# A change to a kernel

A Trainium2 kernel in raw Bass. Each change is traced through the code before it is run; then its result is given, and at the end why.

## The inputs

From the reference program:

~~~python
kernel_name = 'mk_xattn_ffn_d1_seqx_r8_c6ff44'
~~~

The reference program's inputs, by name, type and shape:

~~~text
x: float32 [64, 64, 128]
ctx_1024: float32 [64, 64, 128]
mask_1x1xSxS2_bk1: bool [1, 1, 64, 64]
mask_BxS2_bf0: bool [64, 64]
L0_xattn_Wq: float32 [128, 128]
L0_xattn_bq: float32 [128]
L0_xattn_Wk: float32 [128, 128]
L0_xattn_bk: float32 [128]
L0_xattn_Wv: float32 [128, 128]
L0_xattn_bv: float32 [128]
L0_ffn_w1: float32 [512, 128]
L0_ffn_b1: float32 [512]
L0_ffn_w2: float32 [128, 512]
L0_ffn_b2: float32 [128]
~~~

## The kernel

This version passes the check below.

~~~python
from contextlib import ExitStack
import concourse.bass as bass
from concourse import mybir
ALU = mybir.AluOpType
ACT = mybir.ActivationFunctionType
F32 = mybir.dt.float32
F16 = mybir.dt.float16
F8 = mybir.dt.float8e4
U8 = mybir.dt.uint8
AX_X = mybir.AxisListType.X
B, S, D, H, HD = 64, 64, 128, 16, 8
FF = 4 * D
HALF = 4
GB = 2 * HALF
GT = GB * S
NG = B // GB
TERMS = 3
TR = TERMS * HD
KR = TR + 2
ROW_MAX, ROW_MASK = 2 * KR, 64
MASKED = 4096.0
MAX_SCALE = 1024.0
EPS = 1e-5
STACK_IN = 4 * 16
VC = HD + 1
def constant_rows():
    import numpy as np
    out = np.zeros((2, 128, HALF, 2, S), np.float16)
    for half in range(2):
        out[1, ROW_MAX + 2 * half:ROW_MAX + 2 * half + 2, :, half] = MAX_SCALE
        out[0, (half + 1) * KR - 1, :, half] = MASKED
        out[1, (half + 1) * KR - 1, :, half] = 2 * MASKED
        for p in range(S):
            out[0, ROW_MASK + p, :, half, p] = MASKED
            out[1, ROW_MASK + p, :, half, p] = 2 * MASKED
    return out.reshape(2, 128, 2 * HALF * S)
def xattn_ffn(nc, x, ctx_in, mask_q, mask_t, key_mask, wq, bq, wk, bk, wv, bv, w1, b1, w2, b2,
              ident, ident16, diag_rows, out):
    with ExitStack() as stack:
        def sb(name, shape, dt):
            return stack.enter_context(nc.sbuf_tensor(name, shape, dt))
        def psum(name, shape, dt):
            return stack.enter_context(nc.psum_tensor(name, shape, dt))
        def sem(name):
            return stack.enter_context(nc.semaphore(name))
        q_scratch = nc.dram_tensor("q_scratch", [NG, 2, KR, H, HALF * S], F16, kind="Internal").ap()
        k_scratch = nc.dram_tensor("k_scratch", [NG, 2, KR, H, HALF * S], F16, kind="Internal").ap()
        km_scratch = nc.dram_tensor("km_scratch", [2 * NG, HALF * S], F16, kind="Internal").ap()
        id_sb = sb("id_sb", [128, 128], F32)
        id16_sb = sb("id16_sb", [128, 128], F16)
        wq_sb, wk_sb, wv_sb = (sb(n, [128, D], F32) for n in ("wq_sb", "wk_sb", "wv_sb"))
        bq_sb, bk_sb = (sb(n, [128, 1], F32) for n in ("bq_sb", "bk_sb"))
        bv_sb = sb("bv_sb", [128, D], F32)
        w1_sb = sb("w1_sb", [128, FF], F32)
        b1_sb = sb("b1_sb", [128, 4], F32)
        w2_sb = sb("w2_sb", [128, 4, D], F32)
        w2_q = sb("w2_q", [128, 4, D], F8)
        b2_sb = sb("b2_sb", [1, D], F32)
        b2_q = sb("b2_q", [1, 4, D], F16)
        ones16 = sb("ones16", [1, 128], F16)
        diag_rows_sb = sb("diag_rows_sb", [128, 2, GT], F16)
        flat_rows = sb("flat_rows", [128, 2, S], F16)
        mask_sb = sb("mask_sb", [128, 2, S], U8)
        km_u8 = sb("km_u8", [B, S], U8)
        km16 = sb("km16", [B, S], F16)
        x_all = sb("x_all", [128, NG * HALF, D], F32)
        ctx_sb = sb("ctx_sb", [128, HALF, D], F32)
        stats = [sb(f"stats{n}", [128, HALF, 6], F32) for n in range(2)]
        mean_var = [sb(f"mean_var{n}", [128, HALF, 2], F32) for n in range(2)]
        var_eps = [sb(f"var_eps{n}", [128, HALF], F32) for n in range(2)]
        minus_half = sb("minus_half", [128, HALF], F32)
        rstd = [sb(f"rstd{n}", [128, HALF], F32) for n in range(2)]
        normed = [sb(f"normed{n}", [128, HALF, D], F32) for n in range(2)]
        ctx_t = sb("ctx_t", [128, GT], F32)
        normed_t = [sb(f"normed_t{n}", [128, GT], F32) for n in range(2)]
        q_hi, q_lo, k_hi, k_lo = (sb(n, [128, GT], F16) for n in ("q_hi", "q_lo", "k_hi", "k_lo"))
        q32, k32 = sb("q32", [128, GT], F32), sb("k32", [128, GT], F32)
        v32 = [sb(f"v32_{p}", [128, HALF, D], F32) for p in range(2)]
        v_diag = [sb(f"v_diag{p}", [128, 2, HALF, 2, H, VC], F16) for p in range(2)]
        q_flat = [sb(f"q_flat{p}", [128, H, HALF * S], F16) for p in range(2)]
        k_flat = [sb(f"k_flat{p}", [128, H, HALF * S], F16) for p in range(2)]
        q_diag = [sb(f"q_diag{p}", [128, H, HALF, 2, S], F16) for p in range(2)]
        k_diag = [sb(f"k_diag{p}", [128, H, HALF, 2, S], F16) for p in range(2)]
        row_max = sb("row_max", [128, HALF, H], F32)
        neg_max = sb("neg_max", [128, HALF, 2, H], F16)
        max_rows = sb("max_rows", [2 * H, 2, HALF, S], F16)
        p32 = sb("p32", [128, 2, 512], F32)
        p_hi = sb("p_hi", [128, 4, 512], F16)
        p_lo = sb("p_lo", [128, 4, 512], F16)
        p_sum = sb("p_sum", [128, 2, 8, 2], F32)
        p_inv = sb("p_inv", [128, 2, 8, 2], F32)
        attn_q = sb("attn_q", [128, 2, HALF, 8, HD], F32)
        attn = sb("attn", [128, HALF, 2, 8 * HD], F32)
        h_q = sb("h_q", [128, 4, GT], F8)
        ffn16 = sb("ffn16", [128, HALF, D], F16)
        ps_s1 = psum("ps_s1", [128, 2, 512], F32)
        ps_s2 = psum("ps_s2", [128, 2, 512], F32)
        ps_pv = psum("ps_pv", [128, 2, 512], F32)
        ps_a = psum("ps_a", [128, 512], F32)
        ps_c = psum("ps_c", [128, 512], F32)
        ident_in, wq_in, wk_in, wv_in, ffn_in, diag_rows_in = (
            sem("ident_in"), sem("wq_in"), sem("wk_in"), sem("wv_in"), sem("ffn_in"), sem("diag_rows_in"))
        masks_in, km_in, km_ready, km_stored, flat_rows_set, stacks_set, v_zeroed = (
            sem("masks_in"), sem("km_in"), sem("km_ready"), sem("km_stored"), sem("flat_rows_set"), sem("stacks_set"),
            sem("v_zeroed"))
        v_ones_set, ffn_ready = sem("v_ones_set"), sem("ffn_ready")
        half_set = sem("half_set")
        x_in = [sem(f"x_in{n}") for n in range(4)]
        ctx_loaded = sem("ctx_loaded")
        bn_done = [sem("bn_done0"), sem("bn_done1")]
        var_done = [sem("var_done0"), sem("var_done1")]
        mv_done = [sem("mv_done0"), sem("mv_done1")]
        rstd_done = [sem("rstd_done0"), sem("rstd_done1")]
        normed_done = [sem("normed_done0"), sem("normed_done1")]
        ctx_t_ps, ctx_t_ready = sem("ctx_t_ps"), sem("ctx_t_ready")
        normed_t_ps = [sem("normed_t_ps0"), sem("normed_t_ps1")]
        normed_t_ready = [sem("normed_t_ready0"), sem("normed_t_ready1")]
        k_ps, k32_ready, k_hi_ready, k_lo_ready = sem("k_ps"), sem("k32_ready"), sem("k_hi_ready"), sem("k_lo_ready")
        q_ps, q32_ready, q_hi_ready, q_lo_ready = sem("q_ps"), sem("q32_ready"), sem("q_hi_ready"), sem("q_lo_ready")
        v_ps, v32_ready, v_hi_ready, v_ready = sem("v_ps"), sem("v32_ready"), sem("v_hi_ready"), sem("v_ready")
        km_rows_stored = sem("km_rows_stored")
        k_stored, q_stored = sem("k_stored"), sem("q_stored")
        s1_in, s2_in = [sem("s1_in0"), sem("s1_in1")], [sem("s2_in0"), sem("s2_in1")]
        max_rows_in = sem("max_rows_in")
        s1_ps, max_done, neg_hi_done, neg_lo_done = sem("s1_ps"), sem("max_done"), sem("neg_hi_done"), sem("neg_lo_done")
        max_t_ps, max_rows_ready = sem("max_t_ps"), sem("max_rows_ready")
        s2_ps, exp_done, p_hi_done, p_lo_done = sem("s2_ps"), sem("exp_done"), sem("p_hi_done"), sem("p_lo_done")
        pv_ps, sum_done, inv_done, attn_q_done = sem("pv_ps"), sem("sum_done"), sem("inv_done"), sem("attn_q_done")
        attn_in, x1_done = sem("attn_in"), sem("x1_done")
        f1_ps, h_done, f2_ps, ffn16_done, y_done, y_out = (
            sem("f1_ps"), sem("h_done"), sem("f2_ps"), sem("ffn16_done"), sem("y_done"), sem("y_out"))
        passed_sp, passed_act, passed_pool, passed_dve = (
            sem("passed_sp"), sem("passed_act"), sem("passed_pool"), sem("passed_dve"))
        def later(i):
            return not isinstance(i, int) or i >= 0
        def stacks_loaded(g, p):
            return STACK_IN // 2 * (g - p) + STACK_IN
        def token_tiles(ap, g, half):
            rows = ap.rearrange("(n j) s d -> s n j d", j=HALF)
            return rows[:, bass.ds(2 * g + half, 1)]
        def stages(i):
            if not isinstance(i, int):
                return (True,) * 5
            return tuple(0 <= g < NG for g in (i + 2, i + 1, i, i - 1, i - 2))
        def part(t, half):
            return t[half * S:(half + 1) * S]
        block = stack.enter_context(nc.Block())
        @block.sync
        def _(sp):
            def load(dst, src, signal):
                sp.dma_start(dst, src).then_inc(signal, 16)
            def load_x(g):
                for half in range(2):
                    load(part(x_all, half)[:, g * HALF:(g + 1) * HALF].unsqueeze(1), token_tiles(x, g, half), x_in[min(g, 3)])
            def load_ctx(g):
                if later(g - 1):
                    sp.wait_ge(ctx_t_ps, g)
                    sp.sem_inc(passed_sp, 1)
                for half in range(2):
                    load(part(ctx_sb, half).unsqueeze(1), token_tiles(ctx_in, g, half), ctx_loaded)
            def store_parts(g, scratch, hi, lo, hi_ready, lo_ready, order, stored):
                sp.wait_ge(hi_ready, g + 1)
                sp.wait_ge(lo_ready, g + 1)
                for t, which in enumerate(order):
                    load(scratch[bass.ds(g, 1), :, 1 + t * HD:1 + (t + 1) * HD].rearrange("g n d h t -> (g d h) n t"),
                         (hi, lo)[which][:].rearrange("p (n t) -> p n t", n=2), stored)
            def load_flat(g, flat, scratch, signal):
                for half in range(2):
                    row = half * KR
                    load(flat[row + 1:row + KR], scratch[bass.ds(g, 1), half, 1:KR].rearrange("g p h t -> (g p) h t"), signal)
            def load_diag(g, diag, scratch, signal):
                for half in range(2):
                    row = half * KR
                    load(diag[row:row + KR - 1, :, :, half],
                         scratch[bass.ds(g, 1), half, 0:KR - 1].rearrange("g p h (j s) -> (g p) h j s", j=HALF), signal)
            def load_s1_queries(g, p):
                if later(g - 2):
                    sp.wait_ge(s1_ps, 8 * (g - 1))
                    sp.sem_inc(passed_sp, 1)
                else:
                    sp.wait_ge(stacks_set, 4 * g + 2)
                sp.wait_ge(q_stored, 48 * (g + 1))
                sp.sem_inc(passed_sp, 1)
                load_diag(g, q_diag[p], q_scratch, s1_in[p])
            def load_s1_keys(g, p):
                sp.wait_ge(k_stored, 48 * (g + 1))
                load_flat(g, k_flat[p], k_scratch, s1_in[p])
            def load_s2(g, p):
                if later(g - 2):
                    sp.wait_ge(s2_ps, 8 * (g - 1))
                else:
                    sp.wait_ge(stacks_set, 4 * g + 4)
                load_flat(g, q_flat[p], q_scratch, s2_in[p])
                load_diag(g, k_diag[p], k_scratch, s2_in[p])
            def store_k(g):
                store_parts(g, k_scratch, k_hi, k_lo, k_hi_ready, k_lo_ready, (0, 1, 0), k_stored)
            def store_q(g):
                store_parts(g, q_scratch, q_hi, q_lo, q_hi_ready, q_lo_ready, (0, 0, 1), q_stored)
            def load_max_rows(g, p):
                sp.wait_ge(max_rows_ready, g + 1)
                for half in range(2):
                    row = ROW_MAX + 2 * half
                    load(q_flat[p][row:row + 2], max_rows[:, half].rearrange("p j s -> p (j s)"), max_rows_in)
            def regroup_attention(g):
                sp.wait_ge(attn_q_done, 4 * (g + 1))
                sp.sem_inc(passed_sp, 1)
                if later(g - 1):
                    sp.wait_ge(x1_done, g)
                for head_half in range(2):
                    for half in range(2):
                        load(part(attn, half)[:, :, head_half],
                             part(attn_q, head_half)[:, half].rearrange("p j h d -> p j (h d)"), attn_in)
            def store_y(g):
                sp.wait_ge(y_done, g + 1)
                for half in range(2):
                    load(token_tiles(out, g, half),
                         x_all[half * S:(half + 1) * S, bass.ds(g * HALF, HALF), :].unsqueeze(1), y_out)
            load_x(0)
            load(id_sb[:], ident, ident_in)
            load(wq_sb[:], wq, wq_in)
            load(bq_sb[:], bq, wq_in)
            load_ctx(0)
            load(diag_rows_sb[:], diag_rows, diag_rows_in)
            load(wk_sb[:], wk, wk_in)
            load(bk_sb[:], bk, wk_in)
            load(wv_sb[:], wv, wv_in)
            load(bv_sb[:], bv.broadcast_to([128, D]), wv_in)
            sp.wait_ge(km_ready, 1)
            load(km_scratch.rearrange("n (j s) -> (n j) s", j=HALF), km16[:], km_stored)
            load_x(1)
            sp.wait_ge(km_stored, 16)
            for scratch in (q_scratch, k_scratch):
                for row in (0, KR - 1):
                    load(scratch[:, :, row].rearrange("g n h t -> (g n) h t"),
                         km_scratch.unsqueeze(1).broadcast_to([2 * NG, H, HALF * S]), km_rows_stored)
            sp.wait_ge(km_rows_stored, 64)
            def step(i, p):
                has_a, has_m, has_b, has_c1, has_c2 = stages(i)
                if has_a and not (isinstance(i, int) and i == -2):
                    load_ctx(i + 2)
                if has_c1:
                    regroup_attention(i - 1)
                if has_a:
                    store_q(i + 2)
                if has_m:
                    load_s2(i + 1, 1 - p)
                if has_a:
                    store_k(i + 2)
                if has_m:
                    load_max_rows(i + 1, 1 - p)
                if has_a:
                    load_s1_queries(i + 2, p)
                    load_s1_keys(i + 2, p)
                if has_c2:
                    store_y(i - 2)
            step(-2, 0)
            for dst, src in ((id16_sb, ident16), (w1_sb, w1), (b1_sb, b1), (w2_sb, w2), (b2_sb, b2)):
                load(dst[:], src, ffn_in)
            load_x(2)
            step(-1, 1)
            load_x(3)
            for g in range(4, NG):
                load_x(g)
            for i in range(2):
                step(i, i % 2)
            with sp.Fori(2, NG - 3, 2) as i:
                step(i, 0)
                step(i + 1, 1)
            for i in range(NG - 2, NG + 2):
                step(i, i % 2)
            sp.wait_ge(y_out, 32 * NG)
        @block.gpsimd
        def _(pool):
            nc.gpsimd.dma_start(km_u8[:], key_mask).then_inc(km_in, 16)
            nc.gpsimd.dma_start(mask_sb[ROW_MASK:128, 0], mask_q).then_inc(masks_in, 16)
            nc.gpsimd.dma_start(mask_sb[ROW_MASK:128, 1], mask_t).then_inc(masks_in, 16)
            def split_v(g, p):
                pool.wait_ge(v32_ready, g + 1)
                if later(g - 2):
                    pool.wait_ge(pv_ps, 8 * (g - 1))
                src = v32[p][:].rearrange("p j (h d) -> p j h d", h=H)
                for half in range(2):
                    pool.sem_inc(passed_pool, 1)
                    nc.gpsimd.tensor_copy(part(v_diag[p], half)[:, 0, :, half, :, 0:HD], part(src, half)).then_inc(v_hi_ready, 1)
                    pool.wait_ge(v_hi_ready, 2 * g + half + 1)
                for half in range(2):
                    pool.sem_inc(passed_pool, 1)
                    nc.gpsimd.tensor_tensor(part(v_diag[p], half)[:, 1, :, half, :, 0:HD], part(src, half),
                                            part(v_diag[p], half)[:, 0, :, half, :, 0:HD], ALU.subtract).then_inc(v_ready, 1)
                    pool.wait_ge(v_ready, 2 * g + half + 1)
            def inverse_deviation(g, n):
                pool.wait_ge(var_done[n], g + 1)
                nc.gpsimd.tensor_tensor(rstd[n][:], var_eps[n][:], minus_half[:], ALU.pow).then_inc(rstd_done[n], 1)
                pool.wait_ge(rstd_done[n], g + 1)
            nc.gpsimd.memset(minus_half[:], -0.5).then_inc(half_set, 1)
            pool.wait_ge(half_set, 1)
            def step(i, p):
                has_a, has_m, has_b, has_c1, has_c2 = stages(i)
                if has_a:
                    inverse_deviation(i + 2, 0)
                if has_a and not has_m:
                    for q in range(2):
                        nc.gpsimd.memset(v_diag[q][:].rearrange("p t j n h c -> p (t j n h c)"), 0.0).then_inc(v_zeroed, 1)
                        pool.wait_ge(v_zeroed, q + 1)
                if has_m:
                    split_v(i + 1, 1 - p)
                if has_c1:
                    inverse_deviation(i - 1, 1)
            for i in range(-2, 2):
                step(i, i % 2)
            with pool.Fori(2, NG - 3, 2) as i:
                step(i, 0)
                step(i + 1, 1)
            for i in range(NG - 2, NG + 2):
                step(i, i % 2)
        @block.scalar
        def _(act):
            def context_out(g):
                act.wait_ge(ctx_t_ps, g + 1)
                nc.scalar.copy(ctx_t[:], ps_a[:]).then_inc(ctx_t_ready, 1)
            def with_bias(g, high, high_ready, full, full_ready, low_ready, bias, product, stored):
                act.wait_ge(product, g + 1)
                if later(g - 1):
                    act.wait_ge(stored, 48 * g)
                    act.wait_ge(low_ready, g)
                nc.scalar.activation(high[:], ps_a[:], ACT.Identity, bias=bias[:, 0:1]).then_inc(high_ready, 1)
                nc.scalar.activation(full[:], ps_a[:], ACT.Identity, bias=bias[:, 0:1]).then_inc(full_ready, 1)
            def normed_out(g, n, ps):
                act.wait_ge(normed_t_ps[n], g + 1)
                nc.scalar.copy(normed_t[n][:], ps[:]).then_inc(normed_t_ready[n], 1)
            def max_rows_out(g):
                act.wait_ge(max_t_ps, g + 1)
                if later(g - 1):
                    act.wait_ge(max_rows_in, 32 * g)
                nc.scalar.copy(max_rows[:].rearrange("p n j s -> p j n s"),
                               ps_s1[0:2 * H, 0].bitcast(F16)[:, 0:GT].rearrange("p (j n s) -> p j n s", j=HALF, n=2)
                               ).then_inc(max_rows_ready, 1)
            def hidden(g, c):
                act.wait_ge(f1_ps, 4 * g + c + 1)
                act.sem_inc(passed_act, 1)
                nc.scalar.activation(h_q[:, c], ps_c[:], ACT.Relu, bias=b1_sb[:, c:c + 1], saturate=False).then_inc(h_done, 1)
            def ffn_out(g):
                act.wait_ge(f2_ps, g + 1)
                if isinstance(g, int) and g > 0:
                    act.wait_ge(y_done, g)
                nc.scalar.copy(ffn16[:].rearrange("p j d -> p (j d)"), ps_c[:]).then_inc(ffn16_done, 1)
            def exponentials(g, n):
                act.wait_ge(s2_ps, 8 * g + n + 1)
                if later(g - 1) or n >= 4:
                    act.wait_ge(pv_ps, 8 * g + n - 3)
                nc.scalar.activation(p_hi[:, n % 4], ps_s2[:, n % 2], ACT.Exp, scale=HD ** -0.5).then_inc(p_hi_done, 1)
                if later(g - 1) or n >= 2:
                    act.wait_ge(p_lo_done, 8 * g + n - 1)
                nc.scalar.activation(p32[:, n % 2], ps_s2[:, n % 2], ACT.Exp, scale=HD ** -0.5).then_inc(exp_done, 1)
            def step(i, p):
                has_a, has_m, has_b, has_c1, has_c2 = stages(i)
                for n in range(8):
                    if has_b:
                        exponentials(i, n)
                    if has_c2 and n == 0:
                        normed_out(i - 2, 1, ps_c)
                    if has_a and n == 1:
                        normed_out(i + 2, 0, ps_a)
                    if has_a and n == 2:
                        with_bias(i + 2, q_hi, q_hi_ready, q32, q32_ready, q_lo_ready, bq_sb, q_ps, q_stored)
                    if has_a and n == 3:
                        context_out(i + 2)
                    if has_a and n == 4:
                        with_bias(i + 2, k_hi, k_hi_ready, k32, k32_ready, k_lo_ready, bk_sb, k_ps, k_stored)
                    if has_c2 and 1 <= n < 5:
                        hidden(i - 2, n - 1)
                    if has_c2 and n == 6:
                        ffn_out(i - 2)
                    if has_m and n == 7:
                        max_rows_out(i + 1)
            for i in range(-2, 2):
                step(i, i % 2)
            with act.Fori(2, NG - 3, 2) as i:
                step(i, 0)
                step(i + 1, 1)
            for i in range(NG - 2, NG + 2):
                step(i, i % 2)
        @block.vector
        def _(dve):
            def norm_stats(g, n):
                if n == 0 and isinstance(g, int) and g <= 3:
                    dve.wait_ge(x_in[g], 32 if g < 3 else 32 * (NG - 3))
                if n == 1:
                    dve.wait_ge(x1_done, g + 1)
                dve.sem_inc(passed_dve, 1)
                for j in range(HALF):
                    nc.vector.bn_stats(stats[n][:, j], x_all[:, bass.ds(g * HALF + j, 1), :].rearrange("p a d -> p (a d)")).then_inc(bn_done[n], 1)
                dve.wait_ge(bn_done[n], HALF * (g + 1))
                dve.sem_inc(passed_dve, 1)
                for j in range(HALF):
                    nc.vector.bn_aggr(mean_var[n][:, j], stats[n][:, j]).then_inc(mv_done[n], 1)
                dve.wait_ge(mv_done[n], HALF * (g + 1))
                nc.vector.tensor_scalar(var_eps[n][:], mean_var[n][:, :, 1], EPS, None, ALU.add).then_inc(var_done[n], 1)
            def norm_apply(g, n):
                if n == 1 and later(g - 1):
                    dve.wait_ge(normed_t_ps[1], g)
                dve.wait_ge(rstd_done[n], g + 1)
                for j in range(HALF):
                    nc.vector.tensor_scalar(normed[n][:, j], x_all[:, bass.ds(g * HALF + j, 1), :].rearrange("p a d -> p (a d)"),
                                            mean_var[n][:, j, 0:1], rstd[n][:, j:j + 1], ALU.subtract,
                                            ALU.mult).then_inc(normed_done[n], 1)
            def low_part(g, low, ready, full, high, full_ready, stored):
                dve.wait_ge(full_ready, g + 1)
                if later(g - 1):
                    dve.wait_ge(stored, 48 * g)
                nc.vector.tensor_tensor(low[:], full[:], high[:], ALU.subtract).then_inc(ready, 1)
            def biased_v(g, p):
                dve.wait_ge(v_ps, g + 1)
                nc.vector.tensor_tensor(v32[p][:], ps_a[:].rearrange("p (j d) -> p j d", j=HALF),
                                        bv_sb[:].unsqueeze(1).broadcast_to([128, HALF, D]), ALU.add).then_inc(v32_ready, 1)
            def maxima(i, n):
                dve.wait_ge(s1_ps, 8 * i + n + 1)
                nc.vector.tensor_reduce(row_max[:, n // 2, 8 * (n % 2):8 * (n % 2) + 8],
                                        ps_s1[:, n % 2].rearrange("p (h k) -> p h k", h=8), AX_X,
                                        ALU.max).then_inc(max_done, 1)
            def negate_maxima(i):
                dve.wait_ge(max_done, 8 * (i + 1))
                if later(i - 1):
                    dve.wait_ge(max_t_ps, i)
                nc.vector.tensor_scalar(neg_max[:, :, 0], row_max[:], -1.0 / MAX_SCALE, None, ALU.mult).then_inc(neg_hi_done, 1)
                dve.wait_ge(neg_hi_done, i + 1)
                nc.vector.scalar_tensor_tensor(out=neg_max[:, :, 1], in0=row_max[:], scalar=-1.0 / MAX_SCALE,
                                               in1=neg_max[:, :, 0], op0=ALU.mult, op1=ALU.subtract).then_inc(neg_lo_done, 1)
            def low_p(i, n):
                dve.wait_ge(exp_done, 8 * i + n + 1)
                if later(i - 1) or n >= 4:
                    dve.wait_ge(pv_ps, 8 * i + n - 3)
                nc.vector.tensor_tensor(p_lo[:, n % 4], p32[:, n % 2], p_hi[:, n % 4], ALU.subtract).then_inc(p_lo_done, 1)
            def attention_out(i, pair):
                dve.wait_ge(pv_ps, 8 * i + 4 * pair + 4)
                if pair == 0 and later(i - 1):
                    dve.wait_ge(attn_in, 64 * i)
                products = ps_pv[:, :, 0:8 * 4 * VC].rearrange("p j (h n m c) -> p j h n m c", h=8, n=2, m=2)
                for head_half in range(2):
                    nc.vector.tensor_scalar(part(p_sum, head_half), part(products, head_half)[:, :, :, :, head_half, HD],
                                            1e-30, None, ALU.max).then_inc(sum_done, 1)
                dve.wait_ge(sum_done, 4 * i + 2 * pair + 2)
                nc.vector.reciprocal(p_inv[:], p_sum[:]).then_inc(inv_done, 1)
                dve.wait_ge(inv_done, 2 * i + pair + 1)
                for head_half in range(2):
                    for jj in range(2):
                        ins = nc.vector.tensor_tensor(
                            part(attn_q, head_half)[:, :, 2 * pair + jj],
                            part(products, head_half)[:, jj, :, :, head_half, 0:HD].rearrange("p h n c -> p n h c"),
                            part(p_inv, head_half)[:, jj].rearrange("p h n -> p n h").unsqueeze(3).broadcast_to([S, 2, 8, HD]),
                            ALU.mult)
                    ins.then_inc(attn_q_done, 1)
            def residual(i):
                dve.wait_ge(attn_in, 64 * (i + 1))
                xs = x_all[:, bass.ds(i * HALF, HALF), :]
                nc.vector.tensor_tensor(xs, xs, attn[:].rearrange("p j m c -> p j (m c)"), ALU.add).then_inc(x1_done, 1)
            def add_ffn(i):
                dve.wait_ge(ffn16_done, i + 1)
                xs = x_all[:, bass.ds(i * HALF, HALF), :]
                nc.vector.tensor_tensor(xs, xs, ffn16[:], ALU.add).then_inc(y_done, 1)
            def key_masks():
                dve.wait_ge(km_in, 16)
                nc.vector.tensor_scalar(km16[:], km_u8[:], -MASKED, None, ALU.mult).then_inc(km_ready, 1)
            def set_flat_rows():
                for n in range(2):
                    nc.vector.memset(flat_rows[0:64, n], (1 + n) * MASKED).then_inc(flat_rows_set, 1)
                dve.wait_ge(masks_in, 32)
                nc.vector.tensor_scalar(flat_rows[ROW_MASK:128], mask_sb[ROW_MASK:128], -MASKED, None,
                                        ALU.mult).then_inc(flat_rows_set, 1)
            def set_stacks(flat, diag, n):
                nc.vector.tensor_copy(diag[:].rearrange("p h j n s -> p h (j n s)"),
                                      diag_rows_sb[:, n].unsqueeze(1).broadcast_to([128, H, GT])).then_inc(stacks_set, 1)
                nc.vector.tensor_copy(flat[:].rearrange("p h (j s) -> p (h j) s", s=S),
                                      flat_rows[:, n].unsqueeze(1).broadcast_to([128, H * HALF, S])).then_inc(stacks_set, 1)
            def set_v_ones():
                dve.wait_ge(v_zeroed, 2)
                for q in range(2):
                    for half in range(2):
                        nc.vector.memset(part(v_diag[q], half)[:, 0, :, half, :, HD], 1.0).then_inc(v_ones_set, 1)
            def prepare_ffn():
                dve.wait_ge(ffn_in, 16 * 5)
                nc.vector.memset(ones16[:], 1.0).then_inc(ffn_ready, 1)
                nc.vector.tensor_scalar(w2_q[:], w2_sb[:], 1.0, None, ALU.mult, saturate=False).then_inc(ffn_ready, 1)
                nc.vector.tensor_copy(b2_q[:], b2_sb[:].unsqueeze(1).broadcast_to([1, 4, D])).then_inc(ffn_ready, 1)
            def step(i, p):
                has_a, has_m, has_b, has_c1, has_c2 = stages(i)
                first = has_a and not has_m
                if has_a:
                    norm_stats(i + 2, 0)
                if first:
                    key_masks()
                if has_m:
                    maxima(i + 1, 0)
                for n in range(8):
                    if first and n == 1:
                        set_flat_rows()
                        dve.wait_ge(flat_rows_set, 3)
                        dve.wait_ge(diag_rows_in, 16)
                        set_stacks(k_flat[0], q_diag[0], 0)
                    if first and n == 4:
                        set_stacks(q_flat[0], k_diag[0], 1)
                    if first and n == 7:
                        set_stacks(k_flat[1], q_diag[1], 0)
                        set_stacks(q_flat[1], k_diag[1], 1)
                        set_v_ones()
                    if has_m and n < 7:
                        maxima(i + 1, n + 1)
                    if has_b and n >= 1:
                        low_p(i, n - 1)
                    if has_a and n == 0:
                        norm_apply(i + 2, 0)
                    if has_c1 and n == 2:
                        residual(i - 1)
                    if has_a and n == 3:
                        low_part(i + 2, q_lo, q_lo_ready, q32, q_hi, q32_ready, q_stored)
                    if has_c1 and n == 3:
                        norm_stats(i - 1, 1)
                    if has_c1 and n == 4:
                        norm_apply(i - 1, 1)
                    if has_a and n == 5:
                        low_part(i + 2, k_lo, k_lo_ready, k32, k_hi, k32_ready, k_stored)
                    if has_m and n == 6:
                        negate_maxima(i + 1)
                    if has_b and n == 6:
                        attention_out(i, 0)
                    if has_a and n == 6:
                        biased_v(i + 2, p)
                    if has_c2 and n == 7:
                        add_ffn(i - 2)
                if has_b:
                    low_p(i, 7)
                    attention_out(i, 1)
            step(-2, 0)
            step(-1, 1)
            prepare_ffn()
            for i in range(2):
                step(i, i % 2)
            with dve.Fori(2, NG - 3, 2) as i:
                step(i, 0)
                step(i + 1, 1)
            for i in range(NG - 2, NG + 2):
                step(i, i % 2)
        @block.tensor
        def _(pe):
            def tiles_by_half(t):
                return t[:].rearrange("p (j n s) -> p n j s", j=HALF, n=2)
            def context(g):
                pe.wait_ge(ctx_loaded, 32 * (g + 1))
                pe.wait_ge(q32_ready, g + 1)
                for j in range(HALF):
                    last = nc.tensor.transpose(ps_a[:, j * 128:(j + 1) * 128], ctx_sb[:, j], id_sb[:])
                last.then_inc(ctx_t_ps, 1)
            def keys(g):
                if isinstance(g, int) and g == 0:
                    pe.wait_ge(wk_in, 32)
                pe.wait_ge(ctx_t_ready, g + 1)
                nc.tensor.matmul(ps_a[:], wk_sb[:], tiles_by_half(ctx_t), start=True, stop=True).then_inc(k_ps, 1)
            def values(g):
                if isinstance(g, int) and g == 0:
                    pe.wait_ge(wv_in, 32)
                pe.wait_ge(k32_ready, g + 1)
                for j in range(HALF):
                    last = nc.tensor.matmul(ps_a[:, j * 128:(j + 1) * 128], ctx_t[:, j * 128:(j + 1) * 128], wv_sb[:],
                                            start=True, stop=True)
                last.then_inc(v_ps, 1)
            def transpose_normed(g, n, ps):
                if isinstance(g, int) and g == 0 and n == 0:
                    pe.wait_ge(ident_in, 16)
                pe.wait_ge(normed_done[n], HALF * (g + 1))
                if n == 1 and isinstance(g, int) and g > 0:
                    pe.wait_ge(ffn16_done, g)
                for j in range(HALF):
                    last = nc.tensor.transpose(ps[:, j * 128:(j + 1) * 128], normed[n][:, j], id_sb[:])
                last.then_inc(normed_t_ps[n], 1)
            def transpose_x(g):
                if later(g - 1):
                    pe.wait_ge(v32_ready, g)
                transpose_normed(g, 0, ps_a)
            def queries(g):
                if isinstance(g, int) and g == 0:
                    pe.wait_ge(wq_in, 32)
                pe.wait_ge(normed_t_ready[0], g + 1)
                nc.tensor.matmul(ps_a[:], wq_sb[:], tiles_by_half(normed_t[0]), start=True, stop=True).then_inc(q_ps, 1)
            def scores_for_max(i, n, p):
                j = n // 2
                if n == 0:
                    pe.wait_ge(s1_in[p], stacks_loaded(i, p))
                    if later(i - 1):
                        pe.wait_ge(max_rows_ready, i)
                if later(i - 1) or n >= 2:
                    pe.wait_ge(max_done, 8 * i + n - 1)
                for h in range(8):
                    head = 8 * (n % 2) + h
                    last = nc.tensor.matmul(ps_s1[:, n % 2, h * S:(h + 1) * S], q_diag[p][:, head, j].rearrange("p n s -> p (n s)"),
                                            k_flat[p][:, head, j * S:(j + 1) * S], start=True, stop=True)
                last.then_inc(s1_ps, 1)
            def transpose_maxima(i):
                pe.wait_ge(neg_lo_done, i + 1)
                for j in range(HALF):
                    last = nc.tensor.transpose(ps_s1[0:2 * H, 0].bitcast(F16)[:, j * 128:(j + 1) * 128],
                                               neg_max[:, j].rearrange("p t h -> p (t h)"), id16_sb[:])
                last.then_inc(max_t_ps, 1)
            def scores(i, n, p):
                j, c = n // 2, n % 2
                if n == 0:
                    pe.wait_ge(s2_in[p], stacks_loaded(i, p))
                    pe.wait_ge(max_rows_in, 32 * (i + 1))
                if later(i - 1) or n >= 2:
                    pe.wait_ge(exp_done, 8 * i + n - 1)
                for m in range(8):
                    head = 4 * c + m // 2 + 8 * (m % 2)
                    last = nc.tensor.matmul(ps_s2[:, c, m * S:(m + 1) * S], k_diag[p][:, head, j].rearrange("p n s -> p (n s)"),
                                            q_flat[p][:, head, j * S:(j + 1) * S], start=True, stop=True)
                last.then_inc(s2_ps, 1)
            def weighted_values(i, n, p):
                j, c = n // 2, n % 2
                if n == 0:
                    pe.wait_ge(v_ready, 2 * (i + 1))
                if n % 4 == 0 and (later(i - 1) or n >= 4):
                    pe.wait_ge(attn_q_done, 4 * i + n // 2)
                pe.wait_ge(p_hi_done, 8 * i + n + 1)
                pe.wait_ge(p_lo_done, 8 * i + n + 1)
                for m in range(4):
                    h = 4 * c + m
                    dst = ps_pv[:, j % 2, h * 4 * VC:(h + 1) * 4 * VC].rearrange("p (n m c) -> p n m c", n=2, m=2)
                    for k, (probs, v) in enumerate(((p_hi, 0), (p_hi, 1), (p_lo, 0))):
                        last = nc.tensor.matmul(dst, probs[:, n % 4, m * 128:(m + 1) * 128],
                                                v_diag[p][:, v, j, :, h::8], start=(h == 0 and k == 0), stop=(k == 2),
                                                skip_group_check=True)
                last.then_inc(pv_ps, 1)
            def ffn_up(i, c):
                if c == 0:
                    pe.wait_ge(normed_t_ready[1], i + 1)
                else:
                    pe.wait_ge(h_done, 4 * i + c)
                nc.tensor.matmul(ps_c[:], w1_sb[:, c * 128:(c + 1) * 128], normed_t[1][:], start=True,
                                 stop=True).then_inc(f1_ps, 1)
            def ffn_down(i):
                pe.wait_ge(h_done, 4 * (i + 1))
                nc.tensor.matmul(ps_c[:], ones16[:], b2_q[:].rearrange("p j d -> p (j d)"), start=True, stop=False,
                                 skip_group_check=True)
                for j in range(HALF):
                    for c in range(4):
                        last = nc.tensor.matmul(ps_c[:, j * D:(j + 1) * D], h_q[:, c, j * 128:(j + 1) * 128], w2_q[:, c],
                                                start=False, stop=(c == 3), skip_group_check=True)
                last.then_inc(f2_ps, 1)
            def step(i, p):
                has_a, has_m, has_b, has_c1, has_c2 = stages(i)
                if has_m:
                    scores_for_max(i + 1, 0, 1 - p)
                for n in range(8):
                    if has_m and n < 7:
                        scores_for_max(i + 1, n + 1, 1 - p)
                    if has_b:
                        scores(i, n, p)
                    if has_c2 and n == 0:
                        transpose_normed(i - 2, 1, ps_c)
                    if has_a and n == 1:
                        transpose_x(i + 2)
                    if has_a and n == 2:
                        queries(i + 2)
                    if has_a and n == 3:
                        context(i + 2)
                    if has_a and n == 4:
                        keys(i + 2)
                    if has_a and n == 5:
                        values(i + 2)
                    if has_c2 and 1 <= n < 5:
                        ffn_up(i - 2, n - 1)
                    if has_c2 and n == 6:
                        ffn_down(i - 2)
                    if has_m and n == 7:
                        transpose_maxima(i + 1)
                    if has_b and n >= 3:
                        weighted_values(i, n - 3, p)
                if has_b:
                    for n in range(5, 8):
                        weighted_values(i, n, p)
            step(-2, 0)
            pe.wait_ge(ffn_in, 16 * 5)
            step(-1, 1)
            pe.wait_ge(v_ones_set, 4)
            pe.wait_ge(ffn_ready, 3)
            for i in range(2):
                step(i, i % 2)
            with pe.Fori(2, NG - 3, 2) as i:
                step(i, 0)
                step(i + 1, 1)
            for i in range(NG - 2, NG + 2):
                step(i, i % 2)
def kernel(**inputs):
    import numpy as np
    import concourse.bacc as bacc
    from concourse.bass_utils import run_bass_kernel_spmd
    def by_feature_of_head(w):
        return w.reshape(H, HD, -1).transpose(1, 0, 2).reshape(D, -1)
    a = {k: np.asarray(v) for k, v in inputs.items()}
    mask = a["mask_1x1xSxS2_bk1"].reshape(S, S)
    arrays = {
        "x": a["x"],
        "ctx_in": a["ctx_1024"],
        "mask_q": mask,
        "mask_t": mask.T,
        "key_mask": a["mask_BxS2_bf0"],
        "wq": by_feature_of_head(a["L0_xattn_Wq"]).T,
        "bq": by_feature_of_head(a["L0_xattn_bq"][:, None]),
        "wk": by_feature_of_head(a["L0_xattn_Wk"]).T,
        "bk": by_feature_of_head(a["L0_xattn_bk"][:, None]),
        "wv": a["L0_xattn_Wv"].T,
        "bv": a["L0_xattn_bv"][None],
        "w1": a["L0_ffn_w1"].T,
        "b1": a["L0_ffn_b1"].reshape(4, D).T,
        "w2": a["L0_ffn_w2"].T.reshape(4, 128, D).transpose(1, 0, 2),
        "b2": a["L0_ffn_b2"][None],
        "ident": np.eye(128, dtype=np.float32),
        "ident16": np.eye(128, dtype=np.float16),
        "diag_rows": constant_rows().transpose(1, 0, 2),
    }
    arrays = {k: np.ascontiguousarray(v) for k, v in arrays.items()}
    nc = bacc.Bacc("TRN2", target_bir_lowering=False, num_devices=1)
    args = [nc.dram_tensor(f"in_{k}", v.shape, mybir.dt.from_np(v.dtype), kind="ExternalInput").ap()
            for k, v in arrays.items()]
    out = nc.dram_tensor("out", (B, S, D), F32, kind="ExternalOutput").ap()
    xattn_ffn(nc, *args, out)
    result = run_bass_kernel_spmd(nc, [{f"in_{k}": v for k, v in arrays.items()}], core_ids=[0])
    return result.results[0]["out"]
~~~

## The check

Each version is built for the chip and then run in the instruction-level simulator with its race detector on. The run must end, and the outputs must be finite and agree with the reference within bounds. A version can fail by a data race, a semaphore race, a deadlock, NaN or inf, wrong values, a read of memory that it has not written, or a refusal by the build. The simulator fills memory that was never written with NaN and refuses most reads of bytes that still belong to an earlier tile. The race detector takes semaphore waits and drains, with what follows from them, as order. Queue order serves between TensorE's matmuls and transposes, except in the row-tile case below; on another engine it does not order a compute instruction's write after an earlier compute instruction's read, whatever the distance. It also counts as data races, when nothing orders them, two engines on one PSUM bank and 32-partition quadrant, reads included; two matmuls from different row tiles of one tiling mode into one bank and quadrant; and two Pool instructions in which different Q7 cores both read or both write the same 16 partitions, the cores being counted from each operand's start partition. A wait on an engine's compute instruction covers its earlier compute instructions. Most reads of SBUF or PSUM bytes last written under another tensor's name are refused, padding included.

## Change 1, to the kernel above

~~~diff
--- before.py
+++ after.py
@@ -141,7 +141,13 @@
         def stages(i):
             if not isinstance(i, int):
                 return (True,) * 5
-            return tuple(0 <= g < NG for g in (i + 2, i + 1, i, i - 1, i - 2))
+            return (i != -1 and i + 2 < NG,) + tuple(0 <= g < NG for g in (i + 1, i, i - 1, i - 2))
+        def coming(i):
+            return i + 3 if isinstance(i, int) and i < -1 else i + 2
+        def last_steps(i):
+            return isinstance(i, int) and i >= NG - 1
+        def up_bank(i, c):
+            return (ps_a[:], ps_s1[:, 0], ps_s1[:, 1], ps_c[:])[c] if last_steps(i) else ps_c[:]
         def part(t, half):
             return t[half * S:(half + 1) * S]
         block = stack.enter_context(nc.Block())
@@ -236,30 +242,30 @@
             sp.wait_ge(km_rows_stored, 64)
             def step(i, p):
                 has_a, has_m, has_b, has_c1, has_c2 = stages(i)
-                if has_a and not (isinstance(i, int) and i == -2):
-                    load_ctx(i + 2)
+                if has_a and not (isinstance(i, int) and i == -3):
+                    load_ctx(coming(i))
                 if has_c1:
                     regroup_attention(i - 1)
                 if has_a:
-                    store_q(i + 2)
+                    store_q(coming(i))
                 if has_m:
                     load_s2(i + 1, 1 - p)
                 if has_a:
-                    store_k(i + 2)
+                    store_k(coming(i))
                 if has_m:
                     load_max_rows(i + 1, 1 - p)
                 if has_a:
-                    load_s1_queries(i + 2, p)
-                    load_s1_keys(i + 2, p)
+                    load_s1_queries(coming(i), p)
+                    load_s1_keys(coming(i), p)
                 if has_c2:
                     store_y(i - 2)
-            step(-2, 0)
+            step(-3, 0)
             for dst, src in ((id16_sb, ident16), (w1_sb, w1), (b1_sb, b1), (w2_sb, w2), (b2_sb, b2)):
                 load(dst[:], src, ffn_in)
+            step(-2, 1)
             load_x(2)
             step(-1, 1)
-            load_x(3)
-            for g in range(4, NG):
+            for g in range(3, NG):
                 load_x(g)
             for i in range(2):
                 step(i, i % 2)
@@ -297,8 +303,8 @@
             def step(i, p):
                 has_a, has_m, has_b, has_c1, has_c2 = stages(i)
                 if has_a:
-                    inverse_deviation(i + 2, 0)
-                if has_a and not has_m:
+                    inverse_deviation(coming(i), 0)
+                if isinstance(i, int) and i == -3:
                     for q in range(2):
                         nc.gpsimd.memset(v_diag[q][:].rearrange("p t j n h c -> p (t j n h c)"), 0.0).then_inc(v_zeroed, 1)
                         pool.wait_ge(v_zeroed, q + 1)
@@ -306,7 +312,10 @@
                     split_v(i + 1, 1 - p)
                 if has_c1:
                     inverse_deviation(i - 1, 1)
-            for i in range(-2, 2):
+            step(-3, 0)
+            step(-2, 1)
+            step(-1, 1)
+            for i in range(2):
                 step(i, i % 2)
             with pool.Fori(2, NG - 3, 2) as i:
                 step(i, 0)
@@ -335,10 +344,10 @@
                 nc.scalar.copy(max_rows[:].rearrange("p n j s -> p j n s"),
                                ps_s1[0:2 * H, 0].bitcast(F16)[:, 0:GT].rearrange("p (j n s) -> p j n s", j=HALF, n=2)
                                ).then_inc(max_rows_ready, 1)
-            def hidden(g, c):
+            def hidden(g, c, ps):
                 act.wait_ge(f1_ps, 4 * g + c + 1)
                 act.sem_inc(passed_act, 1)
-                nc.scalar.activation(h_q[:, c], ps_c[:], ACT.Relu, bias=b1_sb[:, c:c + 1], saturate=False).then_inc(h_done, 1)
+                nc.scalar.activation(h_q[:, c], ps, ACT.Relu, bias=b1_sb[:, c:c + 1], saturate=False).then_inc(h_done, 1)
             def ffn_out(g):
                 act.wait_ge(f2_ps, g + 1)
                 if isinstance(g, int) and g > 0:
@@ -360,20 +369,23 @@
                     if has_c2 and n == 0:
                         normed_out(i - 2, 1, ps_c)
                     if has_a and n == 1:
-                        normed_out(i + 2, 0, ps_a)
+                        normed_out(coming(i), 0, ps_a)
                     if has_a and n == 2:
-                        with_bias(i + 2, q_hi, q_hi_ready, q32, q32_ready, q_lo_ready, bq_sb, q_ps, q_stored)
+                        with_bias(coming(i), q_hi, q_hi_ready, q32, q32_ready, q_lo_ready, bq_sb, q_ps, q_stored)
                     if has_a and n == 3:
-                        context_out(i + 2)
+                        context_out(coming(i))
                     if has_a and n == 4:
-                        with_bias(i + 2, k_hi, k_hi_ready, k32, k32_ready, k_lo_ready, bk_sb, k_ps, k_stored)
+                        with_bias(coming(i), k_hi, k_hi_ready, k32, k32_ready, k_lo_ready, bk_sb, k_ps, k_stored)
                     if has_c2 and 1 <= n < 5:
-                        hidden(i - 2, n - 1)
+                        hidden(i - 2, n - 1, up_bank(i, n - 1))
                     if has_c2 and n == 6:
                         ffn_out(i - 2)
                     if has_m and n == 7:
                         max_rows_out(i + 1)
-            for i in range(-2, 2):
+            step(-3, 0)
+            step(-2, 1)
+            step(-1, 1)
+            for i in range(2):
                 step(i, i % 2)
             with act.Fori(2, NG - 3, 2) as i:
                 step(i, 0)
@@ -439,7 +451,7 @@
                 for head_half in range(2):
                     nc.vector.tensor_scalar(part(p_sum, head_half), part(products, head_half)[:, :, :, :, head_half, HD],
                                             1e-30, None, ALU.max).then_inc(sum_done, 1)
-                dve.wait_ge(sum_done, 4 * i + 2 * pair + 2)
+                dve.wait_ge(sum_done, 4 * coming(i) * pair + 2)
                 nc.vector.reciprocal(p_inv[:], p_sum[:]).then_inc(inv_done, 1)
                 dve.wait_ge(inv_done, 2 * i + pair + 1)
                 for head_half in range(2):
@@ -484,9 +496,10 @@
                 nc.vector.tensor_copy(b2_q[:], b2_sb[:].unsqueeze(1).broadcast_to([1, 4, D])).then_inc(ffn_ready, 1)
             def step(i, p):
                 has_a, has_m, has_b, has_c1, has_c2 = stages(i)
-                first = has_a and not has_m
+                first = isinstance(i, int) and i == -3
+                second = isinstance(i, int) and i == -2
                 if has_a:
-                    norm_stats(i + 2, 0)
+                    norm_stats(coming(i), 0)
                 if first:
                     key_masks()
                 if has_m:
@@ -499,8 +512,9 @@
                         set_stacks(k_flat[0], q_diag[0], 0)
                     if first and n == 4:
                         set_stacks(q_flat[0], k_diag[0], 1)
-                    if first and n == 7:
+                    if second and n == 1:
                         set_stacks(k_flat[1], q_diag[1], 0)
+                    if second and n == 4:
                         set_stacks(q_flat[1], k_diag[1], 1)
                         set_v_ones()
                     if has_m and n < 7:
@@ -508,29 +522,30 @@
                     if has_b and n >= 1:
                         low_p(i, n - 1)
                     if has_a and n == 0:
-                        norm_apply(i + 2, 0)
+                        norm_apply(coming(i), 0)
                     if has_c1 and n == 2:
                         residual(i - 1)
                     if has_a and n == 3:
-                        low_part(i + 2, q_lo, q_lo_ready, q32, q_hi, q32_ready, q_stored)
+                        low_part(coming(i), q_lo, q_lo_ready, q32, q_hi, q32_ready, q_stored)
                     if has_c1 and n == 3:
                         norm_stats(i - 1, 1)
                     if has_c1 and n == 4:
                         norm_apply(i - 1, 1)
                     if has_a and n == 5:
-                        low_part(i + 2, k_lo, k_lo_ready, k32, k_hi, k32_ready, k_stored)
+                        low_part(coming(i), k_lo, k_lo_ready, k32, k_hi, k32_ready, k_stored)
                     if has_m and n == 6:
                         negate_maxima(i + 1)
                     if has_b and n == 6:
                         attention_out(i, 0)
                     if has_a and n == 6:
-                        biased_v(i + 2, p)
+                        biased_v(coming(i), p)
                     if has_c2 and n == 7:
                         add_ffn(i - 2)
                 if has_b:
                     low_p(i, 7)
                     attention_out(i, 1)
-            step(-2, 0)
+            step(-3, 0)
+            step(-2, 1)
             step(-1, 1)
             prepare_ffn()
             for i in range(2):
@@ -628,12 +643,12 @@
                                                 v_diag[p][:, v, j, :, h::8], start=(h == 0 and k == 0), stop=(k == 2),
                                                 skip_group_check=True)
                 last.then_inc(pv_ps, 1)
-            def ffn_up(i, c):
+            def ffn_up(i, c, ps, shared):
                 if c == 0:
                     pe.wait_ge(normed_t_ready[1], i + 1)
-                else:
+                elif shared:
                     pe.wait_ge(h_done, 4 * i + c)
-                nc.tensor.matmul(ps_c[:], w1_sb[:, c * 128:(c + 1) * 128], normed_t[1][:], start=True,
+                nc.tensor.matmul(ps, w1_sb[:, c * 128:(c + 1) * 128], normed_t[1][:], start=True,
                                  stop=True).then_inc(f1_ps, 1)
             def ffn_down(i):
                 pe.wait_ge(h_done, 4 * (i + 1))
@@ -656,17 +671,17 @@
                     if has_c2 and n == 0:
                         transpose_normed(i - 2, 1, ps_c)
                     if has_a and n == 1:
-                        transpose_x(i + 2)
+                        transpose_x(coming(i))
                     if has_a and n == 2:
-                        queries(i + 2)
+                        queries(coming(i))
                     if has_a and n == 3:
-                        context(i + 2)
+                        context(coming(i))
                     if has_a and n == 4:
-                        keys(i + 2)
+                        keys(coming(i))
                     if has_a and n == 5:
-                        values(i + 2)
+                        values(coming(i))
                     if has_c2 and 1 <= n < 5:
-                        ffn_up(i - 2, n - 1)
+                        ffn_up(i - 2, n - 1, up_bank(i, n - 1), not last_steps(i))
                     if has_c2 and n == 6:
                         ffn_down(i - 2)
                     if has_m and n == 7:
@@ -676,7 +691,8 @@
                 if has_b:
                     for n in range(5, 8):
                         weighted_values(i, n, p)
-            step(-2, 0)
+            step(-3, 0)
+            step(-2, 1)
             pe.wait_ge(ffn_in, 16 * 5)
             step(-1, 1)
             pe.wait_ge(v_ones_set, 4)
~~~

### Trace

1. Hunks in order, with NG = 64 // 8 = 8.
 - `stages`: has_a becomes `i != -1 and i + 2 < NG`. New helpers are `coming`, `last_steps` and `up_bank` (ps_a, ps_s1 banks 0 and 1, ps_c).
 - SP: group indices go through `coming`; the prologue becomes -3, -2, -1; `load_x(2)` moves (x_in).
 - Pool: `inverse_deviation(coming(i), 0)`; the v_diag memset happens at -3 (v_zeroed); new prologue.
 - ACT: `hidden` takes a bank; `coming` is used; new prologue.
 - DVE `attention_out`: the wait on sum_done becomes `4 * coming(i) * pair + 2`.
 - DVE `step`: `first` is -3, `second` is -2; set_stacks and set_v_ones are spread over both (stacks_set, v_ones_set); `coming`; new prologue.
 - PE: `ffn_up` takes a bank and a `shared` flag that gates the h_done wait; `coming`; new prologue.

2. Schedule by hand. i=-3: has_a (-1 < 8), `coming` gives 0, nothing else. i=-2: has_a, `coming` gives 1; has_m needs 0 <= -1, false. i=-1: no has_a; has_m with group 0. i=0: has_a with group 2, has_m with group 1, has_b with group 0. Middle trip i=3: groups 5, 4, 3, 2, 1. i=5: group 7. i=6: 8 < 8 is false. Each group 0..7 has stage a exactly once, in order. Parity: group 0 gets p=0 and group 1 gets p=1, which agrees with `1 - p` at steps -1 and 0.

3. Do the SP waits for the stacks still match? `set_stacks` adds 2 per call, so stacks_set reaches 2 (k_flat[0], q_diag[0]), 4 (q_flat[0], k_diag[0]), 6 and 8 for the second pair. `load_s1_queries(0, 0)` waits 2, `load_s1_queries(1, 1)` waits 6, `load_s2(0, 0)` waits 4, and `load_s2(1, 1)` waits 8. Every load follows the constants of its own buffer. Closed.

4. Can SP stall in the new prologue? Step -3: `store_q(0)` needs q_hi and q_lo of group 0, which ACT and DVE produce in step -3 from x and ctx loaded before. Step -2: `load_ctx(1)` waits ctx_t_ps 1, given by PE `context(0)`. Step -1: `load_max_rows(0)` waits max_rows_ready 1, which needs `scores_for_max(0)` (s1_in[0] at 64, from four loads of 16 in step -3) and `transpose_maxima(0)`; id16_sb comes with ffn_in, issued after step -3. PE waits ffn_in 80 before its step -1. No x load beyond group 1 is needed until step 0, where `norm_stats(2, 0)` waits x_in[2] at 32, issued before SP step -1. x_in[3] receives groups 3..7, 5 * 32 = 160 = `32 * (NG - 3)`. Closed.

5. Does step -2 on DVE overwrite something of group 0 still in use? `norm_apply(1, 0)` writes normed[0], read by PE `transpose_x(0)`. DVE has already waited on q32_ready 1 in `low_part(0)`, and q32 follows queries, normed_t_ready and that transpose. rstd[0] is rewritten by Pool after var_done[0] 2, which DVE signals after `norm_apply(0)`, whose end is itself covered by that q32_ready wait. with_bias(1) waits q_stored or k_stored 48 and the low part. PE `transpose_x(1)` waits v32_ready 1 before taking ps_a again. v32[1] goes to group 1. Closed.

6. Are the v_diag constants still in time? Pool zeroes both buffers in step -3; `set_v_ones` waits v_zeroed 2. `split_v(0)` writes columns 0:HD while the memset of ones writes column HD, so bytes differ. PE waits v_ones_set 4 after step -1. Closed.

7. The sum_done wait. Each `attention_out` call issues two instructions with `.then_inc(sum_done, 1)`; there are two calls per group. The only increments of sum_done are these, on DVE. Values needed are 4i+2 for pair 0 and 4i+4 for pair 1. The new value is 2 for pair 0 whatever i is, and 4 * (i + 2) + 2 = 4i + 10 for pair 1.

8. First trip, i=0, pair 0: `pv_ps` 4 is met by PE `weighted_values(0, 3)` at n=6. Two maxima raise sum_done to 2, the wait is 2, and it passes correctly. inv_done 1, attn_q_done 2 follow. PE `weighted_values(0, 4)` needs attn_q_done 2, so it proceeds, and pv_ps can reach 8.

9. i=0, pair 1, at the end of DVE step 0: after pv_ps 8, two more maxima raise sum_done to 4. Then `dve.wait_ge(sum_done, 4 * coming(i) * pair + 2)` is 4 * 2 * 1 + 2 = 10. `coming(0)` is 2, since 0 < -1 is false. Can anything raise 4 to 10? The next increments stand in step 1 on the same DVE stream, behind this wait. No other engine touches sum_done. DVE stands still for ever, and SP then waits on attn_q_done 4 in `regroup_attention(0)` with only 2 reached.

10. For i >= 1, pair 0 would wait only on 2, which lets `reciprocal` read p_sum without waiting for the two new maxima; the Trainium skill's Vector engine page says the drain does not make a same-engine read after write safe. That race lies in step 1, which DVE never enters.

11. Remaining: `up_bank` at i = 7, 8, 9 (groups 5, 6, 7). At those steps has_a and has_m are false, so ps_a and ps_s1 have no other writer. The last readers are `biased_v(7)`, `maxima` and `max_rows_out(7)`; PE `scores(7, 0)` waits max_rows_in 256, which comes after max_rows_ready 8 and thus after all of them. `scores(7, 0)` precedes `ffn_up` at n=1. For the next group, `ffn_down` has waited all h_done of the previous one. ps_c for c=3 was read by normed_out before normed_t_ready. Operands are 128 x 512 F32, one bank each. Closed.

12. Weighing: the prologue and bank changes close. The wait for 10 with at most 4 increments possible is certain on every schedule and comes before the too-weak wait of step 10 can act. The forecast is a hang in step 0 on the vector engine.

Verdict before the run: it deadlocks (chance of passing: 2 in 100).

### Result

The version deadlocked.

~~~text
DeadlockException: Deadlock detected!
simulate(): machine quiescent with 43 timeline(s) still parked — deadlock:
  core 0 I-1373: parked on SemWait { wait: SyncWait { sync_type: semaphore, id: 168, ant_name: Some("sum_done"), wait_mode: sem_ge_imm, wait_value: Some(10), wait_reg: None }, receive_overhead_ns: 7 }
  core 0 I-175: parked on SemWait { wait: SyncWait { sync_type: semaphore, id: 170, ant_name: Some("attn_q_done"), wait_mode: sem_ge_imm, wait_value: Some(4), wait_reg: None }, receive_overhead_ns: 0 }
  core 0 I-2601: parked on SemWait { wait: SyncWait { sync_type: semaphore, id: 158, ant_name: Some("max_done"), wait_mode: sem_ge_imm, wait_value: Some(17), wait_reg: None }, receive_overhead_ns: 29 }
[cut]
~~~

## Trying a fix

Step 9 found it: the parked sum_done wait for 10 is `attention_out(0, 1)`, where four increments exist. attn_q_done 4 is SP's regroup; max_done 17 is PE's `scores_for_max(2, 2, 0)`. The cut message hides other lines. Restoring the original count also cures step 10's weak waits.

~~~diff
--- before.py
+++ after.py
@@ -452,5 +452,5 @@
                     nc.vector.tensor_scalar(part(p_sum, head_half), part(products, head_half)[:, :, :, :, head_half, HD],
                                             1e-30, None, ALU.max).then_inc(sum_done, 1)
-                dve.wait_ge(sum_done, 4 * coming(i) * pair + 2)
+                dve.wait_ge(sum_done, 4 * i + 2 * pair + 2)
                 nc.vector.reciprocal(p_inv[:], p_sum[:]).then_inc(inv_done, 1)
                 dve.wait_ge(inv_done, 2 * i + pair + 1)
~~~

Two increments per call and two calls per group make 4i + 2 and 4i + 4, exactly what the restored wait asks, so `reciprocal` follows both maxima and nothing waits for a later step. The prologue, the stacks counts and the bank reuse at steps 7 to 9 recount as ordered. The remaining risk is a second fault in those parts, never reached behind the hang; the recount makes it small. Chance of passing: 93 in 100.

The patched version passed the check.

The pass confirms that the restored count ends the hang and that the prologue and bank changes run with it; no hunk was tested alone, and the patched version was not run on a chip. The patch cures the fault and gives up neither overlap nor any aim of the change. The forecast's "never reached behind the hang" is false of the prologue and of the stacks counts: steps -3 to -1 precede the parked wait, and SP, parked in step 1, had passed its last wait on `stacks_set` in step 0. It holds for steps 7 to 9.

## Why change 1 failed

The rule comes from the code: a wait can pass only if enough increments stand where they can run before it. `sum_done` is raised only in `attention_out`, on the engine that waits for it. Before the change, `4 * i + 2 * pair + 2` equalled the increments issued up to each wait.

A chip would hang as well: the Trainium skill's page on debugging hangs lists unsatisfiable semaphore waits as a usual cause. Not run on a chip.

The trace in hindsight. The forecast before the first run was right, and step 9 decided it. Step 4 wrongly names ctx as a source of q_hi and q_lo: `queries` reads `normed_t[0]`, which comes from x, and ctx feeds only the keys and values; its conclusion stands. Step 10's second fault, `reciprocal` after a wait of only 2 for later groups, was real in the failing code but never reached; the patched version lacks it, since pair 0 of group 1 waits for 6 there. The pass supports, for the checker, the prologue and bank points closed in steps 2 to 6 and 11, because those changes remain in the patched version.

To carry over. When a semaphore threshold formula is rewritten, put in the first group and a later one, with each pair, and compare with the increments that precede the wait: here the first group shows the hang, and only a later one shows the wait that is too weak. A wait on a semaphore that only its own engine raises can get no help from increments that run after it on that engine.
